# A change to a kernel

A Trainium2 kernel in raw Bass. Each change is traced through the code before it is run; then its result is given, and at the end why.

## The inputs

From the reference program:

~~~python
kernel_name = 'mk_decoder_preln_d4_seqx_r8_7ec63b'
~~~

The reference program's inputs, by name, type and shape:

~~~text
x: float32 [1, 1024, 128]
ctx_1024: float32 [1, 6404, 128]
mask_BxS2_bf1: bool [1, 6404]
mask_Bx1x1xS2_ik0: int32 [1, 1, 1, 6404]
L0_attn_W_Q: float32 [128, 128]
L0_attn_W_K: float32 [128, 128]
L0_attn_W_V: float32 [128, 128]
L0_attn_W_O: float32 [128, 128]
L0_xattn_Wq: float32 [128, 1024]
L0_xattn_bq: float32 [1024]
L0_xattn_Wk: float32 [128, 1024]
L0_xattn_bk: float32 [1024]
L0_xattn_Wv: float32 [128, 1024]
L0_xattn_bv: float32 [1024]
L0_xattn_Wo: float32 [1024, 128]
L0_xattn_bo: float32 [128]
L0_ffn_w1_w: float32 [512, 128]
L0_ffn_w1_s: float32 [512]
L0_ffn_w2_w: float32 [512, 128]
L0_ffn_w2_s: float32 [512]
L0_ffn_h1_w: float32 [512, 512]
L0_ffn_h1_s: float32 [512]
L0_ffn_h2_w: float32 [512, 512]
L0_ffn_h2_s: float32 [512]
L0_ffn_w3_w: float32 [128, 512]
L0_ffn_w3_s: float32 [128]
L1_attn_Wq: float32 [128, 1024]
L1_attn_bq: float32 [1024]
L1_attn_Wk: float32 [128, 1024]
L1_attn_bk: float32 [1024]
L1_attn_Wv: float32 [128, 1024]
L1_attn_bv: float32 [1024]
L1_attn_Wo: float32 [1024, 128]
L1_attn_bo: float32 [128]
L1_xattn_Wq: float32 [128, 128]
L1_xattn_Wkv: float32 [128, 256]
L1_ffn_W1: float32 [512, 128]
L1_ffn_b1: float32 [512]
L1_ffn_W2: float32 [128, 512]
L1_ffn_b2: float32 [128]
L2_attn_W_in: float32 [192, 128]
L2_attn_W_gate: float32 [192, 128]
L2_attn_conv_w: float32 [192, 1, 4]
L2_attn_conv_b: float32 [192]
L2_attn_W_out: float32 [128, 192]
L2_attn_rg_in_w: float32 [192, 192]
L2_attn_rg_in_b: float32 [192]
L2_attn_rg_gate_w: float32 [192, 192]
L2_attn_rg_gate_b: float32 [192]
L2_attn_forget_lambda: float32 [192]
L2_attn_mlp_gate_w: float32 [192, 128]
L2_attn_mlp_up_w: float32 [192, 128]
L2_attn_mlp_down_w: float32 [128, 192]
L2_attn_norm1_w: float32 [128]
L2_attn_norm2_w: float32 [128]
L2_xattn_Wq: float32 [128, 128]
L2_xattn_Wk: float32 [128, 128]
L2_xattn_Wv: float32 [128, 128]
L2_xattn_Wo: float32 [128, 128]
L2_ffn_sim_matrix: float32 [128, 16]
L2_ffn_gates: float32 [16]
L2_ffn_q_proj: float32 [16, 128, 128]
L2_ffn_k_proj: float32 [16, 128, 128]
L2_ffn_v_proj: float32 [16, 128, 128]
L2_ffn_o_proj: float32 [16, 128, 128]
L3_attn_W_Q: float32 [8, 16, 16]
L3_attn_W_K: float32 [8, 16, 16]
L3_attn_W_V: float32 [8, 16, 16]
L3_attn_W_G: float32 [128, 128]
L3_attn_W_O: float32 [128, 128]
L3_attn_gn_weight: float32 [128]
L3_attn_gn_bias: float32 [128]
L3_xattn_Wq: float32 [128, 128]
L3_xattn_bq: float32 [128]
L3_xattn_Wk: float32 [128, 128]
L3_xattn_bk: float32 [128]
L3_xattn_Wv: float32 [128, 128]
L3_xattn_bv: float32 [128]
L3_xattn_Wo: float32 [128, 128]
L3_xattn_bo: float32 [128]
L3_ffn_gate: float32 [128, 8]
L3_ffn_experts_w1: float32 [8, 128, 512]
L3_ffn_experts_w2: float32 [8, 512, 128]
L3_ffn_experts_w3: float32 [8, 128, 512]
~~~

## The kernel

This version passes the check below. Parts that the changes do not touch are left out, as marked.

~~~python
from contextlib import ExitStack
import math
import numpy as np
import concourse.bass as bass
from concourse import mybir
F32 = mybir.dt.float32
BF16 = mybir.dt.bfloat16
I32 = mybir.dt.int32
U32 = mybir.dt.uint32
ALU = mybir.AluOpType
ACT = mybir.ActivationFunctionType
AX = mybir.AxisListType.X
D = 128
S = 1024
HALF = 512
TOK_TILES = S // 128
CHUNK = 512
# ... lines 18 to 22 left out
class Signal:
    def __init__(self, sem):
        self.sem, self.n, self.base = sem, 0, 0
    def up(self):
        self.n += 1
        return self.sem, 1
# ... lines 29 to 31 left out
    def at(self, k):
        assert k > 0
        return self.sem, self.base + k
# ... lines 35 to 37 left out
    def all(self):
        return self.sem, self.n
class Kernel:
    def __init__(self, nc, ctx):
        self.nc, self.ctx, self.semaphores, self.idle, self.tiles = nc, ctx, {}, [], 0
        self.ps = ctx.enter_context(nc.psum_tensor("ps", [128, 8, HALF], F32))
    def named(self, name):
        if name not in self.semaphores:
            self.semaphores[name] = self.idle.pop(0) if self.idle else Signal(self.ctx.enter_context(self.nc.semaphore(f"{name}_{self.tiles}")))
# ... lines 47 to 55 left out
    def tile(self, stack, name, shape, dt=F32):
        self.tiles += 1
        return stack.enter_context(self.nc.sbuf_tensor(f"{name}_{self.tiles}", list(shape), dt))
    def load(self, stack, arrived, name, src, shape=None, dt=F32):
# ... lines 60 to 62 left out
    def barrier(self, *landed):
        for sig in landed:
            self.nc.sync.wait_ge(*sig.all())
        self.nc.all_engine_barrier()
def layer_norm(k, src, dst, tmp, center=True, weight=None, after=None):
    nc, ps, C = k.nc, k.ps, k.consts
# ... lines 69 to 71 left out
    def pe():
        if center:
            for h, sl in enumerate(HALVES):
                if after:
                    nc.tensor.wait_ge(*after[h])
                nc.tensor.matmul(ps[:, h, :], lhsT=C.mean[:], rhs=src[:, sl], start=True, stop=True).then_inc(*mean_done.up())
        for h, sl in enumerate(HALVES):
            nc.tensor.wait_ge(*squared.at(h + 1))
            nc.tensor.matmul(ps[:, 2 + h, :], lhsT=C.mean[:], rhs=tmp[:, sl], start=True, stop=True).then_inc(*var_done.up())
    def act():
# ... lines 82 to 87 left out
        for h, sl in enumerate(HALVES):
            nc.scalar.wait_ge(*var_done.at(h + 1))
            nc.scalar.activation(tmp[:, sl], ps[:, 2 + h, :], ACT.Sqrt, bias=C.eps[:, 0:1]).then_inc(*rooted.up())
# ... lines 91 to 107 left out
def ffn_ternary_gated(k, io, X, stack):
    nc, ps = k.nc, k.ps
    F = io["L0_ffn_w1_w"].shape[1]
    T = F // 128
    arrived, gate_mm, gated, up_mm, upped, one_mm, first, two_mm, second, down_mm, x_added = k(
# ... lines 113 to 121 left out
    for e in (nc.tensor, nc.scalar, nc.vector):
        e.wait_ge(*arrived.all())
    def pe():
# ... lines 125 to 142 left out
        for half, sl in enumerate(HALVES):
            nc.tensor.wait_ge(*first.at((half + 1) * T))
# ... lines 145 to 153 left out
    def act():
        for half, sl in enumerate(HALVES):
            for m in range(T):
                nc.scalar.wait_ge(*gate_mm.at(half * T + m + 1))
                nc.scalar.activation(a[:, m, sl], ps[:, 4 + m, :], ACT.Silu, scale=s1[:, m:m + 1]).then_inc(*gated.up())
        for half, sl in enumerate(HALVES):
            for m in range(T):
                nc.scalar.wait_ge(*one_mm.at(half * T + m + 1))
                nc.scalar.activation(b[:, m, sl], ps[:, 4 - 4 * half + m, :], ACT.Gelu, scale=t1[:, m:m + 1]).then_inc(*first.up())
        for half, sl in enumerate(HALVES):
            for m in range(T):
                nc.scalar.wait_ge(*two_mm.at(half * T + m + 1))
                nc.scalar.activation(a[:, m, sl], ps[:, 4 - 4 * half + m, :], ACT.Gelu, scale=t2[:, m:m + 1]).then_inc(*second.up())
# ... lines 167 to 178 left out
def ternary(k, arrived, w, work, s, bank, name):
    nc, ps = k.nc, k.ps
    summed, mean_of, ternarized = k(name + "_summed", name + "_mean", name + "_step")
    n = w.shape[-1]
    def pe():
        nc.tensor.wait_ge(*summed.at(1))
        nc.tensor.matmul(ps[:, bank, 0:1], lhsT=k.consts.mean[:], rhs=s[:, 0:1], start=True, stop=True).then_inc(*mean_of.up())
# ... lines 186 to 204 left out
def ffn_ternary_gelu(k, io, X, stack):
    nc, ps = k.nc, k.ps
# ... lines 207 to 217 left out
    nc.scalar.wait_ge(*arrived.all())
    first = ternary(k, arrived.all(), w1[:], work[:, 0, :], s[:, 0, :], 4, "w1")
    second = ternary(k, arrived.all(), w2[:].rearrange("p k n -> p (k n)"), work[:, 1, :], s[:, 1, :], 5, "w2")
    def pe():
        nc.tensor.wait_ge(*first)
# ... lines 223 to 232 left out
    def act():
        for half, sl in enumerate(HALVES):
            for m in range(T):
                nc.scalar.wait_ge(*hid_mm.at(half * T + m + 1))
                nc.scalar.activation(a[:, m, sl], ps[:, 4 - 4 * half + m, :], ACT.Gelu, bias=b1[:, m:m + 1]).then_inc(*hidden.up())
# ... lines 238 to 244 left out
def recurrent_block(k, io, X, stack):
    nc, ps = k.nc, k.ps
# ... lines 247 to 264 left out
    for e in (nc.tensor, nc.scalar, nc.vector):
        e.wait_ge(*arrived.all())
    def decay_act():
        nc.scalar.activation(c[:, 0, :], lam[:], ACT.Abs).then_inc(*softplus.up())
        nc.scalar.wait_ge(*softplus.at(1))
        nc.scalar.activation(c[:, 0, :], c[:, 0, :], ACT.Exp, scale=-1.0).then_inc(*softplus.up())
        nc.scalar.wait_ge(*softplus.at(2))
        nc.scalar.activation(c[:, 0, :], c[:, 0, :], ACT.Ln, bias=1.0).then_inc(*softplus.up())
# ... lines 273 to 303 left out
    def gates_act():
# ... lines 305 to 312 left out
        for half, sl in enumerate(HALVES):
            for m in range(T):
                nc.scalar.wait_ge(*rg_mm.at(2 * half + m + 1))
                nc.scalar.activation(rg[:, m, sl], ps[0:R, 4 + 2 * half + m, :], ACT.Sigmoid, bias=gate_b[:, m:m + 1]).then_inc(*rg_done.up())
        for half, sl in enumerate(HALVES):
            for m in range(T):
                nc.scalar.wait_ge(*ig_mm.at(2 * half + m + 1))
                nc.scalar.activation(ig[:, m, sl], ps[0:R, 2 * half + m, :], ACT.Sigmoid, bias=in_b[:, m:m + 1]).then_inc(*ig_done.up())
        nc.scalar.wait_ge(*decay_set.at(2))
        nc.scalar.wait_ge(*rg_done.at(4))
        for m in range(T):
            nc.scalar.activation(rg[:, m, :], rg[:, m, :], ACT.Exp, scale=c[:, 1, m:m + 1]).then_inc(*decayed.up())
# ... lines 325 to 327 left out
        for m in range(T):
            nc.scalar.wait_ge(*beta_step.at(m + 1))
            nc.scalar.activation(t1[:, m, :], t1[:, m, :], ACT.Sqrt, scale=-1.0, bias=k.consts.one_eps[0:R, 0:1]).then_inc(*beta_set.up())
# ... lines 331 to 400 left out
    nc, ps = k.nc, k.ps
# ... lines 402 to 423 left out
def spread_rows(k, rows, sel, n, dst, after):
    nc, ps = k.nc, k.ps
    spread_mm, spread = k("spread_mm", "spread")
    def pe():
        for mark in after:
            nc.tensor.wait_ge(*mark)
        for m in range(n):
            for h, sl in enumerate(HALVES):
# ... lines 432 to 434 left out
                nc.tensor.matmul(ps[:, 4 + i % 4, :], lhsT=sel[:, m, :], rhs=rows[:, sl], start=True, stop=True).then_inc(*spread_mm.up())
# ... lines 436 to 444 left out
def ffn_experts(k, io, X, stack):
    nc, ps = k.nc, k.ps
# ... lines 447 to 458 left out
    top, both = k.tile(stack, "top", [128, TOK_TILES, 8]), k.tile(stack, "both", [128, TOK_TILES, 2])
# ... lines 460 to 475 left out
    def route_pe():
        nc.tensor.wait_ge(*gate_in.all())
# ... lines 478 to 573 left out
    nc, ps = k.nc, k.ps
# ... lines 575 to 596 left out
def cosformer(k, io, X, stack):
    nc, ps = k.nc, k.ps
# ... lines 599 to 623 left out
    def constants():
# ... lines 625 to 628 left out
        p.memset(zero_row[:], 0.0).then_inc(*made.up())
        p.wait_ge(*made.at(1))
# ... lines 631 to 637 left out
        copied.then_inc(*made.up())
        for half, sl in enumerate(HALVES):
            nc.tensor.wait_ge(*made.at(2))
# ... lines 641 to 647 left out
    def pe():
# ... lines 649 to 716 left out
        nc.tensor.wait_ge(*arrived.all())
# ... lines 718 to 746 left out
    def act():
# ... lines 748 to 752 left out
        def relate(p, x, dst, bias, b, sig):
# ... lines 754 to 756 left out
            nc.scalar.activation(dst[:, p % 2, :], ps[:, b:b + 2, :].rearrange("p a n -> p (a n)"), ACT.Relu, bias=bias[:, p:p + 1]).then_inc(*sig.up())
        nc.scalar.wait_ge(*arrived.all())
# ... lines 759 to 780 left out
    def dve():
# ... lines 782 to 795 left out
        def scale(p):
# ... lines 797 to 807 left out
        nc.vector.wait_ge(*arrived.all())
# ... lines 809 to 840 left out
def retention(k, io, X, stack):
    nc, ps = k.nc, k.ps
# ... lines 843 to 857 left out
    rows, mine = k.tile(stack, "set_rows", [128, 4, 2]), k.tile(stack, "mine", [128, 2])
    group, mask = k.tile(stack, "group", [128, 8, 16]), k.tile(stack, "mask", [128, HALF])
    zero_row = k.tile(stack, "zero_row", [1, HALF], BF16)
    def constants():
# ... lines 862 to 866 left out
        p.memset(zero_row[:], 0.0).then_inc(*made.up())
        p.wait_ge(*made.at(1))
        p.affine_select(out=rows[:], in_=rows[:], compare_op=ALU.is_ge, fill=0.0, base=0, pattern=[[-32, 4], [-16, 2]], channel_multiplier=1)
        p.affine_select(out=group[:], in_=group[:], compare_op=ALU.is_ge, fill=0.0, base=0, pattern=[[-16, 8], [0, 16]], channel_multiplier=1)
        p.affine_select(out=mask[:, 0:128], in_=mask[:, 0:128], compare_op=ALU.is_ge, fill=0.0, base=0, pattern=[[1, 128]], channel_multiplier=-1).then_inc(*made.up())
        p.wait_ge(*made.at(2))
        p.affine_select(out=rows[:], in_=rows[:], compare_op=ALU.is_ge, fill=0.0, base=15, pattern=[[32, 4], [16, 2]], channel_multiplier=-1)
        p.affine_select(out=group[:], in_=group[:], compare_op=ALU.is_ge, fill=0.0, base=15, pattern=[[16, 8], [0, 16]], channel_multiplier=-1).then_inc(*made.up())
        v.wait_ge(*made.at(3))
        v.tensor_reduce(mine[:], rows[:].rearrange("p a g -> p g a"), AX, ALU.add).then_inc(*sets_ready.up())
    constants()
    normed = layer_norm(k, X, h, tmp)
    def project_pe():
        nc.tensor.wait_ge(*arrived.all())
        nc.tensor.wait_ge(*made.at(3))
# ... lines 882 to 892 left out
    def project_dve():
        nc.vector.wait_ge(*arrived.all())
# ... lines 895 to 908 left out
    def project_act():
        nc.scalar.wait_ge(*made.at(3))
# ... lines 911 to 979 left out
    def act():
# ... lines 981 to 986 left out
        def root(half):
            nc.scalar.wait_ge(*squares_mm.at(half + 1))
            nc.scalar.activation(sq[:, HALVES[half]], ps[:, 6, :], ACT.Sqrt, bias=k.consts.eps[:, 0:1]).then_inc(*rooted.up())
# ... lines 990 to 1004 left out
    def dve():
# ... lines 1006 to 1019 left out
        for n in range(len(units)):
            if diagonal(n):
# ... lines 1022 to 1024 left out
                nc.vector.tensor_tensor(Pr[:, n % 8, :, 0:width(n)], ps[:, 2 * (n % 3):2 * (n % 3) + 2, 0:width(n)],
                                        mask[:, 0:width(n)].unsqueeze(1).to_broadcast([128, 2, width(n)]), ALU.mult).then_inc(*taken_dve.up())
# ... lines 1027 to 1039 left out
def softmax_heads(k, Q, K, values, dv, O, heads, causal, heads_in, stack):
    nc, ps = k.nc, k.ps
# ... lines 1042 to 1063 left out
    def pe():
        for n in range(N + 3):
# ... lines 1066 to 1076 left out
            if 0 <= m < N:
                nc.tensor.wait_ge(*exp_done.at(m + 1))
                for c, count in groups_of(m):
# ... lines 1080 to 1082 left out
                    for j in range(count):
                        t = 4 * c + j
                        mm = nc.tensor.transpose(ps[:, 4 + c, j * 128:(j + 1) * 128], Pq[:, m % 4, t * 128:(t + 1) * 128], k.consts.ident[:])
# ... lines 1086 to 1096 left out
    def copies(e, op, on, n, done):
        for c, count in groups_of(n):
            if on_act(n, c) == on:
# ... lines 1100 to 1102 left out
                op(PT[:, n % 2, c * HALF:c * HALF + count * 128], ps[:, 4 + c, 0:count * 128]).then_inc(*done.up())
    def act():
        for n in range(N + 2):
            if n < N:
# ... lines 1107 to 1111 left out
                nc.scalar.activation(Pq[:, n % 4, 0:width], scores, ACT.Exp, bias=st[:, n % 4, 0:1], accum_out=st[:, n % 4, 1:2]).then_inc(*exp_done.up())
            if n >= 2:
                copies(nc.scalar, nc.scalar.copy, True, n - 2, act_turned)
    def dve():
        for n in range(N + 3):
            if n < N:
# ... lines 1118 to 1120 left out
                if causal:
                    nc.vector.tensor_tensor(scores[:, width - 128:width], scores[:, width - 128:width], k.consts.below[:], ALU.add).then_inc(*shaded.up())
# ... lines 1123 to 1141 left out
class SmallCausal:
    def __init__(self, k, stack):
        nc = k.nc
        made, reduced, self.ready = k("sets_made", "sets_reduced", "sets_ready")
        rows, first = k.tile(stack, "set_rows", [128, 4, 4]), k.tile(stack, "set_first", [128, 4, 4])
        block = k.tile(stack, "set_block", [128, 4, 32])
        self.mine, self.at, self.but = (k.tile(stack, n, [128, 4]) for n in ("mine", "at", "but"))
        self.pick, self.spread = k.tile(stack, "pick", [128, 4, 128]), k.tile(stack, "spread", [128, 4, 4, 32])
        p = nc.gpsimd
        for t in (rows, block):
            p.memset(t[:], 1.0)
        p.memset(first[:], 0.0)
        p.memset(self.pick[:], 0.0)
        p.memset(self.spread[:], 0.0).then_inc(*made.up())
        p.wait_ge(*made.at(1))
        p.affine_select(out=first[:], in_=first[:], compare_op=ALU.not_equal, fill=1.0, base=0, pattern=[[-32, 4], [-8, 4]], channel_multiplier=1)
        p.affine_select(out=rows[:], in_=rows[:], compare_op=ALU.is_ge, fill=0.0, base=0, pattern=[[-32, 4], [-8, 4]], channel_multiplier=1)
        p.affine_select(out=block[:], in_=block[:], compare_op=ALU.is_ge, fill=0.0, base=0, pattern=[[-32, 4], [0, 32]], channel_multiplier=1).then_inc(*made.up())
# ... lines 1160 to 1166 stand in the diff
        v.wait_ge(*reduced.at(1))
        v.tensor_scalar(self.but[:], self.at[:], -1.0, 1.0, ALU.mult, ALU.add)
        for g in range(4):
            v.tensor_scalar(self.pick[:, g, 8 * g:128], k.consts.ident[:, 0:128 - 8 * g], self.mine[:, 0:1], None, ALU.mult)
            last = v.tensor_scalar(self.spread[:, g, :, 8 * g:8 * g + 8], block[:, :, 0:8], self.at[:, 1:2], None, ALU.mult)
        last.then_inc(*self.ready.up())
def causal_attention(k, io, X, stack):
    nc, ps = k.nc, k.ps
    H, d = 16, 8
    arrived, ones_set, qk_mm, rotating, q_set, q16_set, k_set, k16_set = k(
        "weights", "ones_set", "qk_mm", "rotating", "q_set", "q16_set", "k_set", "k16_set")
    maxima_mm, shaded, reduced, negated, turned, rows_set, scored, exp_done, selected, weighed, out_copied, zeroed = k(
        "maxima_mm", "shaded", "reduced", "negated", "turned", "rows_set", "scored", "exp_done", "selected", "weighed", "out_copied", "zeroed")
    sums_mm, inverted, heads_mm, scaled, out_mm, x_added = k("sums_mm", "sums_inverted", "heads_mm", "scaled", "out_mm", "x_added")
    names = ("W_V", "W_Q", "W_Q_turned", "W_K", "W_K_turned", "W_O")
    w = {n: k.load(stack, arrived, n, io["L0_attn_" + n]) for n in names}
    with ExitStack() as early:
        table = {n: k.load(early, arrived, n, io["rope_" + n]) for n in ("q_cos", "q_sin", "k_cos", "k_sin")}
        rotated_k, by_sin = k.tile(early, "rotated_k", [D, S]), k.tile(early, "by_sin", [D, 2, HALF])
    Oc, On, inverse = k.tile(stack, "Oc", [128, 2, 4, HALF]), k.tile(stack, "On", [128, 2, HALF]), k.tile(stack, "inverse", [128, 2, HALF])
    h, tmp = k.tile(stack, "h", [D, S]), k.tile(stack, "tmp", [D, S])
    V = k.tile(stack, "V", [128, TOK_TILES, H, d + 1])
    Qz, Kz = k.tile(stack, "Qz", [128, 4, S]), k.tile(stack, "Kz", [128, 4, S])
    Q16, K16 = k.tile(stack, "Q16", [128, 4, S], BF16), k.tile(stack, "K16", [128, S], BF16)
# ... lines 1191 to 1201 stand in the diff
    row_tile = lambda a: slice(32 * a, 32 * a + 32)
    maxima_units, score_units = [], []
    for b, (c, g) in enumerate(blocks):
        for i in range(4 * c, 4 * c + 4):
            for lo in range(0, 128 * (i + 1), HALF):
                for pair in range(2):
                    n = min(HALF, 128 * (i + 1) - lo)
                    maxima_units.append((b, i, lo, n, pair, lo + n == 128 * (i + 1)))
        for kt in range(4 * c + 4):
# ... lines 1211 to 1217 left out
        ms = m_of[b + 1] if b < 7 else []
        n = len(s_of[b])
        for x in range(0, n, 2):
            if x < n - 2:
                plan += [("maxima", m) for m in ms[len(ms) * x // (n - 2):len(ms) * (x + 2) // (n - 2)]]
            elif b < 7:
                plan.append(("turn", b + 1))
            plan += [("scores", s_of[b][x]), ("scores", s_of[b][x + 1])]
    diagonals_m = [n for n, u in enumerate(maxima_units) if u[5]]
# ... lines 1227 to 1233 stand in the diff
            for n, name in enumerate(("W_Q", "W_Q_turned", "W_K", "W_K_turned")):
                nc.tensor.matmul(ps[:, 4 * half + n, :], lhsT=w[name][:], rhs=h[:, sl], start=True, stop=True).then_inc(*qk_mm.up())
    def project_dve():
        nc.vector.wait_ge(*arrived.all())
        for half, sl in enumerate(HALVES):
            for n, x in enumerate("qk"):
                i = 3 * (2 * half + n)
                nc.vector.wait_ge(*qk_mm.at(4 * half + 2 * n + 2))
                nc.vector.tensor_tensor(raw[x][:, sl], ps[:, 4 * half + 2 * n, :], table[x + "_cos"][:, sl], ALU.mult).then_inc(*rotating.up())
# ... lines 1243 to 1246 left out
                nc.vector.tensor_tensor(raw[x][:, sl], raw[x][:, sl], by_sin[:, n, :], ALU.add).then_inc(*rotating.up())
            nc.vector.wait_ge(*sets.ready.at(1))
            nc.vector.wait_ge(*rotating.at(6 * half + 3))
            for g in range(4):
                nc.vector.tensor_scalar(Qz[:, g, sl], raw["q"][:, sl], sets.mine[:, g:g + 1], None, ALU.mult).then_inc(*q_set.up())
    def project_act():
        nc.scalar.wait_ge(*sets.ready.at(1))
        for half, sl in enumerate(HALVES):
            nc.scalar.wait_ge(*rotating.at(6 * half + 6))
            nc.scalar.copy(K16[:, sl], raw["k"][:, sl]).then_inc(*k16_set.up())
            for g in range(4):
                nc.scalar.wait_ge(*q_set.at(4 * half + g + 1))
                nc.scalar.copy(Q16[:, g, sl], Qz[:, g, sl]).then_inc(*q16_set.up())
                nc.scalar.activation(Kz[:, g, sl], raw["k"][:, sl], ACT.Identity, bias=sets.at[:, spare(g):spare(g) + 1], scale=sets.but[:, spare(g):spare(g) + 1]).then_inc(*k_set.up())
# ... lines 1261 to 1266 stand in the diff
            nc.tensor.wait_ge(*taken[slot])
            taken[slot] = when_free
        def maxima(n, slot):
            b, i, lo, width, pair, _ = maxima_units[n]
            c, g = blocks[b]
            if n == m_of[b][0]:
                nc.tensor.wait_ge(*q16_set.at(4 * c + g + 1))
                nc.tensor.wait_ge(*k16_set.at(c + 1))
            take(slot, reduced.at(n + 1))
# ... lines 1276 to 1279 left out
        def turn(b, slot):
            nc.tensor.wait_ge(*(reduced.at(m_of[b][-1] + 1) if b < 4 else negated.at(b - 3)))
            take(slot, rows_set.at(b + 1))
            for i in range(4):
                mm = nc.tensor.matmul(ps[:, 2 * slot, i * 128:(i + 1) * 128], lhsT=mz[:, blocks[b][1], i].rearrange("p a r -> p (a r)"), rhs=k.consts.ident[:], start=True, stop=True)
# ... lines 1285 to 1317 left out
        spread = sets.spread[:].rearrange("p g a r -> p g (a r)")
        nc.tensor.wait_ge(*zeroed.at(1))
        done = 0
        for u, (kind, n) in enumerate(plan):
# ... lines 1322 to 1325 left out
            else:
# ... lines 1327 to 1333 left out
                if n == last_unit[6] + 12:
                    nc.tensor.wait_ge(*inverted.at(1))
                    gather(0, sets.pick, 6, range(4), True, heads_mm)
# ... lines 1337 to 1342 left out
        gather(1, sets.pick, 2, range(3), False, None)
        gather(1, spread, 0, (3,), True, sums_mm)
        gather(1, sets.pick, 2, (3,), True, heads_mm)
# ... lines 1346 to 1368 left out
    def dve():
        below = k.consts.below[:].unsqueeze(1).to_broadcast([128, 2, 128])
        for u, (kind, n) in enumerate(plan):
            banks = slice(2 * (u % 3), 2 * (u % 3) + 2)
            if kind == "maxima":
# ... lines 1374 to 1383 left out
                last.then_inc(*reduced.up())
                if k.masked and b in (6, 7):
                    x = m_of[b].index(n)
                    if b == 6 and x < k.context.chunks:
                        k.masked.keep()
                    if b == 7 and x % 2 and x // 2 < len(k.masked.spans):
                        k.masked.add_up()
            elif kind == "turn":
                c, g = blocks[n]
                if c == 1:
                    nc.vector.wait_ge(*reduced.at(m_of[n][-1] + 1))
# ... lines 1395 to 1397 left out
        if k.masked:
# ... lines 1399 to 1415 left out
def attention_of_experts(k, io, X, stack):
    nc, ps = k.nc, k.ps
# ... lines 1418 to 1420 left out
     norm_rooted, step, topped, exped, scaled, project_mm, moved, values_turned, values) = k(
# ... lines 1422 to 1450 left out
    for e in (nc.tensor, nc.scalar, nc.vector):
        e.wait_ge(*arrived.all())
    normed = layer_norm(k, X, h, tmp)
    def route_pe():
        nc.tensor.matmul(ps[:, 4, 0:E], lhsT=k.consts.ones[0:1, :], rhs=gates[0:1, :], start=True, stop=True).then_inc(*gates_mm.up())
        nc.tensor.wait_ge(*sim_squared.at(1))
        nc.tensor.matmul(ps[:, 5, 0:E], lhsT=k.consts.mean[:], rhs=g[:, 0, :], start=True, stop=True).then_inc(*sim_mm.up())
# ... lines 1458 to 1465 left out
    def route_act():
# ... lines 1467 to 1473 left out
        nc.scalar.activation(g[:, 1, :], ps[:, 5, 0:E], ACT.Sqrt, scale=float(D)).then_inc(*sim_rooted.up())
# ... lines 1475 to 1554 left out
    def project_act():
        nc.scalar.wait_ge(*project_mm.at(E))
        for n, dst in enumerate((Q, K, Vt)):
            for half, sl in enumerate(HALVES):
                nc.scalar.activation(dst[:, 0, sl], ps[:, 2 * n + half, :], ACT.Copy, scale=1.0 / math.sqrt(D) if n == 0 else 1.0).then_inc(*moved.up())
        for half in range(2):
            nc.scalar.wait_ge(*values_turned.at(half + 1))
            nc.scalar.copy(V[:, 4 * half:4 * half + 4, :], ps[:, 6 + half, :].rearrange("p (j d) -> p j d", d=D)).then_inc(*values.up())
# ... lines 1563 to 1597 left out
def cross_1(k, io, X, stack):
    nc, ps, ctx = k.nc, k.ps, k.context
    scale = 1.0 / math.sqrt(D)
# ... lines 1601 to 1617 left out
    tiles = [(2 * u, 2 * u + 1) for u in range(full // 2)]
# ... lines 1619 to 1627 left out
    def constants():
# ... lines 1629 to 1631 left out
        nc.gpsimd.wait_ge(*ctx.arrived.all())
# ... lines 1633 to 1637 left out
    def query_pe():
        nc.tensor.wait_ge(*arrived.all())
        nc.tensor.transpose(ps[:, 6, 0:128], wk[:], k.consts.ident[:]).then_inc(*turned_mm.up())
# ... lines 1641 to 1656 left out
    def query_dve():
        for half, sl in enumerate(HALVES):
            nc.vector.wait_ge(*absorbed_mm.at(half + 1))
            nc.vector.tensor_scalar(Q[:, sl], ps[:, half, :], scale, None, ALU.mult).then_inc(*query_set.up())
# ... lines 1661 to 1663 left out
    def pe():
# ... lines 1665 to 1683 left out
        def rows(half):
# ... lines 1685 to 1722 left out
        nc.tensor.wait_ge(*ctx.arrived.all())
# ... lines 1724 to 1730 left out
        for n in range(2 * U):
            half, u = n // U, n % U
            if n == 0:
                rows(0)
            scores(n)
            if half == 0:
                for m in range(M + M * u // (U - 3), M + min(M, M * (u + 1) // (U - 3))):
                    maxima(m)
                if u == U - 2:
                    rows(1)
# ... lines 1741 to 1748 left out
    def act():
# ... lines 1750 to 1752 left out
        for n in range(2 * U):
# ... lines 1754 to 1761 left out
            r, count = rows_of(tiles[u][0]), len(tiles[u])
            nc.scalar.activation(Pr[0:r, n % 4, 0:count, :].rearrange("p a n -> p (a n)"), ps[0:r, 2 * (n % 2):2 * (n % 2) + count, :].rearrange("p a n -> p (a n)"),
# ... lines 1764 to 1767 left out
    def pool():
        done = 0
        for n in range(2 * U):
# ... lines 1771 to 1773 left out
            r, count = rows_of(tiles[u][0]), len(tiles[u])
            into, src = Ps[0:r, half, 0:count, :], Pr[0:r, n % 4, 0:count, :]
# ... lines 1776 to 1782 left out
    def dve():
        def maxima(m):
# ... lines 1785 to 1787 left out
            nc.vector.tensor_reduce(red[:, half, i, s:s + 1], ps[:, b:b + 2, :].rearrange("p a n -> p (a n)")[:, 0:n], AX, ALU.max, negate=True).then_inc(*reduced.up())
        def parts(half):
            nc.vector.wait_ge(*reduced.at(M * (half + 1)))
# ... lines 1791 to 1813 left out
class Context:
    def __init__(self, k, io, stack):
# ... lines 1816 to 1819 left out
        self.tiles = -(-self.n_keys // 128)
# ... lines 1821 to 1825 left out
    def tiles_in(self, c):
        return min(TPC, self.tiles - TPC * c)
    def keys_in(self, c):
        return min(CHUNK, self.n_keys - CHUNK * c)
class MaskedContext:
    def __init__(self, k, io, ctx):
        nc = k.nc
        self.k, self.ctx, self.stack, self.early = k, ctx, ExitStack(), ExitStack()
        mask, n, tiles = io["mask_BxS2_bf1"], ctx.n_keys, ctx.tiles
        full, rest = n // 128, n % 128
        self.spread_in, self.tiles_in, self.padded, self.kept, self.dropped, self.added, self.mean_set, self.replaced, self.step, self.counted, self.bias_set = k.keep(
            "mask_spread_in", "mask_tiles_in", "mask_padded", "mask_kept", "mask_dropped", "mask_added", "mask_mean", "mask_replaced", "mask_step", "mask_counted", "mask_bias")
        self.t, self.bias = k.tile(self.stack, "ctx_masked", [128, ctx.padded]), k.tile(self.stack, "key_bias", [128, tiles])
        self.mask, self.drop = (k.tile(self.early, name, [128, ctx.padded], mask.dtype) for name in ("mask", "mask_drop"))
        raw, by_tile = k.tile(self.early, "raw", [tiles, 128], mask.dtype), k.tile(self.early, "by_tile", [tiles, 128])
        self.sums, self.stats = k.tile(self.early, "sums", [128, 8]), k.tile(self.early, "stats", [128, 4])
        self.spans = [(lo, min(2 * CHUNK, n - lo)) for lo in range(0, n, 2 * CHUNK)]
        nc.vector.memset(self.stats[:], 0.0)
        nc.vector.memset(self.mask[:, n:ctx.padded], 1)
        nc.vector.memset(raw[:], 0).then_inc(*self.padded.up())
        nc.scalar.wait_ge(*self.padded.at(1))
        nc.scalar.dma_start(raw[0:full, :], mask[0:full * 128].rearrange("(c n) -> c n", n=128)).then_inc(*self.tiles_in.dma())
# ... lines 1848 to 1855 stand in the diff
        nc.vector.tensor_reduce(self.stats[0:tiles, 0:1], by_tile[:], AX, ALU.add).then_inc(*self.step.up())
# ... lines 1857 to 1872 stand in the diff
        c, v = self.n_kept, self.k.nc.vector
        if c == 0:
            v.wait_ge(*self.ctx.arrived.all())
            v.wait_ge(*self.spread_in.all())
        v.tensor_tensor(self.t[:, self.chunk(c)], self.ctx.t[:, self.chunk(c)], self.mask[:, self.chunk(c)], ALU.mult).then_inc(*self.kept.up())
        self.n_kept += 1
    def add_up(self):
        u, v = self.n_added, self.k.nc.vector
        lo, n = self.spans[u]
        v.wait_ge(*self.kept.at(-(-(lo + n) // CHUNK)))
        v.tensor_reduce(self.sums[:, u:u + 1], self.t[:, lo:lo + n], AX, ALU.add).then_inc(*self.added.up())
        self.n_added += 1
    def mean(self):
        v, U = self.k.nc.vector, len(self.spans)
        v.wait_ge(*self.added.at(U))
        v.tensor_reduce(self.stats[:, 2:3], self.sums[:, 0:U], AX, ALU.add).then_inc(*self.mean_set.up())
        v.wait_ge(*self.mean_set.at(1))
        v.wait_ge(*self.step.at(5))
        v.tensor_tensor(self.stats[:, 3:4], self.stats[:, 2:3], self.stats[:, 1:2], ALU.mult).then_inc(*self.mean_set.up())
    def replace(self):
        c, v = self.n_replaced, self.k.nc.vector
        sl = self.chunk(c)
        if c == 0:
            v.wait_ge(*self.kept.at(self.ctx.chunks))
            v.wait_ge(*self.mean_set.at(2))
            v.wait_ge(*self.dropped.at(1))
        v.scalar_tensor_tensor(self.t[:, sl], self.drop[:, sl], self.stats[:, 3:4], self.t[:, sl], ALU.mult, ALU.add).then_inc(*self.replaced.up())
# ... lines 1900 to 1905 stand in the diff
            self.add_up()
            if self.n_added == len(self.spans):
                self.mean()
        for _ in range(self.n_replaced, self.ctx.chunks):
            self.replace()
        if some:
            self.k.barrier(self.spread_in, self.tiles_in)
        self.early.close()
def cross_0(k, io, X, stack):
    nc, ps, ctx = k.nc, k.ps, k.context
    P, C, KT, d = 8, ctx.chunks, ctx.tiles, 64
    N, LAG = P * C, C + 1
    scale = 1.0 / math.sqrt(d)
    k.masked.left()
    (weights, zeroed, constant_mm, constant_set, reduced, key_mm, value_mm, query_mm, maxima_mm, rows_mm, sums_mm, out_mm, key_set, key_copied, value_set,
     query_set, query_copied, rows_step, rows_set, sums_set, scored, exp_done, weighed, acc_copied, summed0, summed1, inverse_step, x_added) = k(
        "weights", "zeroed", "constant_mm", "constant_set", "reduced", "key_mm", "value_mm", "query_mm", "maxima_mm", "rows_mm", "sums_mm", "out_mm", "key_set",
# ... lines 1923 to 1927 left out
    wo = k.load(stack, weights, "wo", io["L0_xattn_Wo"].rearrange("(k p) n -> p k n", p=128), [128, P, D])
    h = k.tile(stack, "h", [D, S])
    masked, key_bias = k.masked.t, k.masked.bias
# ... lines 1931 to 1946 left out
    for e in (nc.tensor, nc.scalar, nc.vector):
        e.wait_ge(*weights.all())
# ... lines 1949 to 1954 left out
    def taken_off(i, q):
        if i < C and q in by_act:
            return copied.at(len(by_act) * i + by_act.index(q) + 1)
        return reduced.at((8 - len(by_act)) * min(i, C) + (sum(x not in by_act for x in range(q + 1)) if i < C else 8 * (i - C) + q + 1))
    def others_at(g, s):
        return [(item, p) for item, p in ((item, pair_for(g, s, turn, step)) for item, turn, step in
                (("queries", -1, 1), ("rows", C, 1), ("sums", LAG + C, 1), ("output", LAG + C + 2, 2))) if p is not None]
# ... lines 1962 to 1969 left out
    def pe():
# ... lines 1971 to 2015 left out
        def keys_and_values(i, j):
            take_banks(4, *([key_copied.at(i + 1)] if i < N else []), *([value_set.at(j + 1)] if 0 <= j < N else []))
            if i < N:
                p, c = i // C, i % C
                nc.tensor.matmul(ps[:, 4, :], lhsT=wk[:, p * 128:(p + 1) * 128], rhs=masked[:, c * CHUNK:(c + 1) * CHUNK], start=True, stop=True).then_inc(*key_mm.up())
# ... lines 2021 to 2031 left out
        def rows(p):
            take_banks(4, rows_set.at(p + 1))
            nc.tensor.wait_ge(*rows_step.at(3 * p + 3))
            for q in range(8):
                for a in range(2):
                    mm = nc.tensor.matmul(ps[head(a), 4 + q // 4, (q % 4) * 128:(q % 4 + 1) * 128], lhsT=mz[:, q, a, :], rhs=k.consts.ident16[:], start=True, stop=True)
# ... lines 2038 to 2086 left out
    def act():
        def exponential(j, s, half):
# ... lines 2089 to 2097 left out
            nc.scalar.activation(Pr[:, t % 4, half].rearrange("p a n -> p (a n)"), ps[:, 2 * half:2 * half + 2, :].rearrange("p a n -> p (a n)"), ACT.Exp,
                                 bias=key_bias[:, kt:kt + 1]).then_inc(*exp_done.up())
        pair = ps[:, 4:6, :].rearrange("p a n -> p (a n)")
        for g, j, steps in turns():
            for s in range(steps):
# ... lines 2103 to 2112 left out
                if s == 0 and g + 1 < N:
# ... lines 2114 to 2117 left out
                    nc.scalar.activation(Kr[:, i % 16, :], ps[:, 4, :], ACT.Identity, bias=bk[:, i // C:i // C + 1]).then_inc(*key_set.up())
                    if i >= 2:
                        nc.scalar.wait_ge(*maxima_mm.at(8 * (i - 1)))
                    nc.scalar.activation(Kb[:, i % 2, :], ps[:, 4, :], ACT.Identity, bias=bk[:, i // C:i // C + 1]).then_inc(*key_copied.up())
# ... lines 2122 to 2145 left out
    def dve():
# ... lines 2147 to 2155 left out
        both = ps[:, 4:6, :]
# ... lines 2157 to 2168 left out
        for g, j, steps in turns():
            for s in range(steps):
                for q in maxima_at(g, s, steps):
# ... lines 2172 to 2179 left out
                    nc.vector.tensor_reduce(red[:, g // C % 2, q, :, g % C], ps[:, maxima_bank(g, s, steps, q):maxima_bank(g, s, steps, q) + 2, 0:ctx.keys_in(g % C)], AX, ALU.max).then_inc(*reduced.up())
                p = pair_for(g, s, -1, 1)
                if p is not None:
# ... lines 2183 to 2186 left out
                    nc.vector.tensor_scalar(Q[:, p % 3, :], both.rearrange("p a n -> p (a n)"), bq[:, p:p + 1], scale, ALU.add, ALU.mult).then_inc(*query_set.up())
# ... lines 2188 to 2260 left out
        self.k, self.io, self.name, self.softmax, self.masked, self.w, self.bias, self.out = k, io, name, softmax, masked, w, bias, out
        self.H, self.d, self.dv = 16, 8, 9 if softmax else 8
        self.rows = 52 if softmax else 48
# ... lines 2264 to 2280 left out
def small_fetch(k, A, Kp, p, key_in, lo=0, hi=None):
    nc, sl = k.nc, slice(lo, hi or k.context.padded)
    for a in range(2):
        for first, last, t0, t1 in A.term_rows():
            nc.sync.dma_start(Kp[64 * a + first:64 * a + last, p % 3, sl], A.K[t0:t1, 2 * p + a, :, sl]).then_inc(*key_in.dma())
        if A.softmax:
            nc.sync.dma_start(Kp[64 * a + 32:64 * a + 36, p % 3, sl], A.key_rows[:, sl]).then_inc(*key_in.dma())
def small_prepare(k, A, X, Q, Kp, stack):
    nc, ps, ctx, io = k.nc, k.ps, k.context, A.io
    C, T = ctx.chunks, ctx.tiles
    (weights, query_mm, query_out, query_split, query_stored, rows_set, mask_in, spread_in, mask_padded, mask_step, rows_stored, keep_set) = k(
        "weights", "query_mm", "query_out", "query_split", "query_stored", "query_rows", "mask_in", "spread_in", "mask_padded", "mask_step", "rows_stored", "keep_set")
# ... lines 2293 to 2303 left out
    if A.softmax:
        src, fill = A.masked
        full, left = ctx.n_keys // CHUNK, ctx.n_keys % CHUNK
        m, t, raw = k.tile(stack, "mask", [C, CHUNK]), k.tile(stack, "mask_rest", [C, CHUNK]), k.tile(stack, "mask_raw", [C, CHUNK], src.dtype)
# ... lines 2308 to 2310 left out
    def pe():
        nc.tensor.wait_ge(*weights.all())
# ... lines 2313 to 2315 left out
        nc.tensor.wait_ge(*ctx.arrived.all())
# ... lines 2317 to 2341 left out
    def dve():
        def query_parts():
            nc.vector.wait_ge(*weights.all())
            for half, sl in enumerate(HALVES):
                nc.vector.wait_ge(*query_mm.at(half + 1))
                nc.vector.tensor_scalar(Qf[:, sl], ps[:, 4 + half, :], bq[:, 0:1] if A.bias else 0.0, 1.0 / math.sqrt(A.d), ALU.add, ALU.mult).then_inc(*query_out.up())
# ... lines 2348 to 2357 left out
        def mask_rows():
# ... lines 2359 to 2366 left out
            nc.vector.tensor_copy(m[:], raw[:]).then_inc(*mask_step.up())
# ... lines 2368 to 2401 left out
        if A.softmax:
            nc.vector.wait_ge(*spread_in.dmas(1))
# ... lines 2404 to 2411 left out
    def pool():
        if A.softmax:
            nc.gpsimd.memset(raw[:], 0).then_inc(*mask_padded.up())
            nc.gpsimd.memset(spread[:, ctx.n_keys:ctx.padded], 0).then_inc(*mask_padded.up())
            nc.gpsimd.wait_ge(*weights.all())
            nc.gpsimd.tensor_copy(A.V[:, :, :, 8], valid[:, 0:T].unsqueeze(2).to_broadcast([128, T, A.H])).then_inc(*valid_set.up())
    def sp():
# ... lines 2419 to 2427 left out
        if A.softmax:
            nc.sync.wait_ge(*mask_padded.at(2))
            nc.sync.dma_start(raw[0:full, :], src[0:full * CHUNK].rearrange("(c n) -> c n", n=CHUNK)).then_inc(*mask_in.dma())
            nc.sync.dma_start(raw[full:full + 1, 0:left], src[full * CHUNK:ctx.n_keys].unsqueeze(0)).then_inc(*mask_in.dma())
            nc.sync.dma_start(spread[:, 0:ctx.n_keys], src.unsqueeze(0).to_broadcast([128, ctx.n_keys])).then_inc(*spread_in.dma())
# ... lines 2433 to 2440 left out
        for c in range(C):
            store(c)
            if c == 2:
                nc.sync.wait_ge(*query_stored.all())
                for p in range(8):
                    for a in range(2):
                        for first, last, t0, t1 in A.term_rows():
                            nc.sync.dma_start(Q[64 * a + first:64 * a + last, p, :], A.Q[t0:t1, 2 * p + a]).then_inc(*A.query_in.dma())
                if A.softmax:
                    nc.sync.wait_ge(*rows_stored.all())
# ... lines 2451 to 2460 left out
    k.barrier(weights, *([mask_in, spread_in, rows_stored] if A.softmax else []), query_stored, *key_stored, A.query_in)
def small_softmax(k, A, Q, Kp, stack):
    nc, ps, ctx = k.nc, k.ps, k.context
    P, C, KT = 8, ctx.chunks, ctx.tiles
    N, LAG = P * C, C + 1
    scored, exp_done, weighed, maxima_mm, reduced, merged, rows_step, rows_mm, rows_set, out_copied, out_stored0, out_stored1, zeroed = k(
# ... lines 2467 to 2506 left out
    def pe():
# ... lines 2508 to 2512 left out
        def maxima(i, u):
            first, n, b = units(i)[u]
# ... lines 2515 to 2547 left out
        def rows(p):
# ... lines 2549 to 2596 left out
    def dve():
        nc.vector.memset(zero_row[:], 0.0).then_inc(*zeroed.up())
        for g in range(N):
            if g >= 2:
                nc.vector.wait_ge(*merged.at(g - 1))
            for u, (first, n, b) in enumerate(units(g)):
                nc.vector.wait_ge(*maxima_mm.at(unit_number(g, u) + 1))
                nc.vector.tensor_reduce(red_flat[:, g % 2, first:first + n], ps[:, b:b + n, 0:ctx.keys_in(g % C)], AX, ALU.max).then_inc(*reduced.up())
            nc.vector.wait_ge(*reduced.at(unit_number(g + 1, 0)))
# ... lines 2606 to 2625 left out
def small_sigmoid(k, A, Q, Kp, stack):
    nc, ps, ctx = k.nc, k.ps, k.context
    P, KT = 8, ctx.tiles
    T = P * KT
    first = lambda u: 7 * (u // 2) + 4 * (u % 2)
# ... lines 2631 to 2690 left out
    def act():
        done = 0
        for u in range(U):
            n = min(first(u + 1), 4 * T) - first(u)
            nc.scalar.wait_ge(*scored.at(u + 1))
            if u >= 6:
                nc.scalar.wait_ge(*weighed.at((first(u) + n - 1 - 21) // 4 + 1))
# ... lines 2698 to 2712 left out
def small_output(k, A, X, stack):
    nc, ps, io = k.nc, k.ps, A.io
# ... lines 2715 to 2731 left out
    def dve():
# ... lines 2733 to 2735 left out
        nc.vector.wait_ge(*weights.all())
# ... lines 2737 to 2750 left out
    def pe():
        nc.tensor.wait_ge(*weights.all())
# ... lines 2753 to 2778 left out
class Constants:
    def __init__(self, k, stack):
        nc = k.nc
        made, copied = k("made", "copied")
        self.mean, self.ident = k.tile(stack, "mean", [128, 128]), k.tile(stack, "ident", [128, 128])
        self.eps, self.one_eps = k.tile(stack, "eps", [128, 1]), k.tile(stack, "one_eps", [128, 1])
        self.zero = k.tile(stack, "zero", [1, HALF])
        self.ones, self.ones_col, self.ones16 = k.tile(stack, "ones", [1, 128]), k.tile(stack, "ones_col", [128, 1]), k.tile(stack, "ones16", [128, 16])
# ... lines 2787 to 2793 left out
        nc.gpsimd.memset(self.below[:], 0.0).then_inc(*made.up())
        nc.gpsimd.wait_ge(*made.at(1))
        nc.gpsimd.affine_select(out=self.ident[:], in_=self.ident[:], compare_op=ALU.not_equal, fill=1.0, base=0,
                                pattern=[[-1, 128]], channel_multiplier=1).then_inc(*made.up())
# ... lines 2798 to 2801 left out
        nc.vector.wait_ge(*made.at(2))
        nc.vector.tensor_copy(self.ident16[:], self.ident[:]).then_inc(*copied.up())
# ... lines 2804 to 2808 left out
        k.consts = Constants(k, ctx)
        k.context = Context(k, io, ctx) if {1, 4, 7, 10} & set(layers) else None
        k.masked = MaskedContext(k, io, k.context) if 1 in layers else None
# ... lines 2812 to 2874 left out
def tables():
# ... lines 2876 to 2889 left out
    scale = (np.arange(0, d, 2) + 0.4 * d) / (1.4 * d)
# ... lines 2891 to 2913 left out
~~~

## The check

Each version is built for the chip and then run in the instruction-level simulator with its race detector on. The run must end, and the outputs must be finite and agree with the reference within bounds. A version can fail by a data race, a semaphore race, a deadlock, NaN or inf, wrong values, a read of memory that it has not written, or a refusal by the build. The simulator fills memory that was never written with NaN and refuses most reads of bytes that still belong to an earlier tile.

## Change 1, to the kernel above

~~~diff
--- before.py
+++ after.py
@@ -1160,7 +1160,10 @@
         p.wait_ge(*made.at(2))
         p.affine_select(out=rows[:], in_=rows[:], compare_op=ALU.is_ge, fill=0.0, base=7, pattern=[[32, 4], [8, 4]], channel_multiplier=-1)
         p.affine_select(out=block[:], in_=block[:], compare_op=ALU.is_ge, fill=0.0, base=31, pattern=[[32, 4], [0, 32]], channel_multiplier=-1).then_inc(*made.up())
-        v = nc.vector
+        self.k, self.rows, self.first, self.block, self.made, self.reduced = k, rows, first, block, made, reduced
+    def finish(self):
+        k, rows, first, block, made, reduced = self.k, self.rows, self.first, self.block, self.made, self.reduced
+        v = k.nc.vector
         v.wait_ge(*made.at(3))
         v.tensor_reduce(self.mine[:], rows[:].rearrange("p a g -> p g a"), AX, ALU.add)
         v.tensor_reduce(self.at[:], first[:].rearrange("p a g -> p g a"), AX, ALU.add).then_inc(*reduced.up())
@@ -1191,11 +1194,12 @@
     Pr = k.tile(stack, "Pr", [128, 8, 2, HALF])
     mz, red = k.tile(stack, "mz", [128, 4, 4, 4, 32]), k.tile(stack, "red", [128, 2, 2, 4, 4])
     zero_row = k.tile(stack, "zero_row", [1, HALF], BF16)
+    sets = SmallCausal(k, stack)
     nc.gpsimd.memset(V[:, :, :, d:d + 1], 1.0)
     nc.gpsimd.memset(mz[:], 0.0)
     nc.gpsimd.memset(zero_row[:], 0.0).then_inc(*zeroed.up())
-    sets = SmallCausal(k, stack)
     normed = layer_norm(k, X, h, tmp)
+    sets.finish()
     raw = {"q": tmp, "k": rotated_k}
     blocks = [(c, g) for c in range(2) for g in range(4)]
     spare = lambda g: (g + 1) % 4
@@ -1227,7 +1231,12 @@
     diagonals_s = [n for n, u in enumerate(score_units) if u[5]]
     last_unit = [max(s_of[b]) for b in range(8)]
     values = values_by_token(k, h, w["W_V"], H, d, V, [arrived.all(), normed[0], normed[1]])
+    if k.masked:
+        k.masked.count()
     def project_pe():
+        if k.masked:
+            nc.tensor.wait_ge(*k.masked.step.at(4))
+            nc.tensor.wait_ge(*k.masked.bias_set.at(1))
         for half, sl in enumerate(HALVES):
             if half:
                 nc.tensor.wait_ge(*values)
@@ -1261,6 +1270,8 @@
     project_pe()
     project_dve()
     project_act()
+    if k.masked:
+        k.masked.drops()
     def pe():
         taken = [rotating.at(6), rotating.at(6), rotating.at(12)]
         def take(slot, when_free):
@@ -1848,8 +1859,10 @@
         if rest:
             nc.scalar.dma_start(raw[full:full + 1, 0:rest], mask[full * 128:n].unsqueeze(0)).then_inc(*self.tiles_in.dma())
         nc.scalar.dma_start(self.mask[:, 0:n], mask.unsqueeze(0).to_broadcast([128, n])).then_inc(*self.spread_in.dma())
-        nc.scalar.wait_ge(*self.spread_in.all())
-        nc.scalar.activation(self.drop[:], self.mask[:], ACT.Identity, bias=k.consts.ones_col[:, 0:1], scale=-1.0).then_inc(*self.dropped.up())
+        self.raw, self.by_tile, self.n_tiles = raw, by_tile, tiles
+        self.n_kept = self.n_added = self.n_replaced = 0
+    def count(self):
+        k, nc, raw, by_tile, tiles = self.k, self.k.nc, self.raw, self.by_tile, self.n_tiles
         nc.vector.wait_ge(*self.tiles_in.all())
         nc.vector.tensor_scalar(by_tile[:], raw[:], 0.0, None, ALU.not_equal).then_inc(*self.step.up())
         nc.vector.wait_ge(*self.step.at(1))
@@ -1857,16 +1870,19 @@
         nc.vector.wait_ge(*self.step.at(2))
         nc.vector.tensor_scalar(by_tile[:], raw[:], 0.0, MASKED, ALU.is_equal, ALU.mult).then_inc(*self.step.up())
         nc.tensor.wait_ge(*self.step.at(2))
-        nc.tensor.matmul(k.ps[:, 7, 0:1], lhsT=k.consts.mean[:], rhs=self.stats[:, 0:1], start=True, stop=True).then_inc(*self.counted.up())
+        nc.tensor.matmul(k.ps[:, 0, 0:1], lhsT=k.consts.mean[:], rhs=self.stats[:, 0:1], start=True, stop=True).then_inc(*self.counted.up())
         nc.tensor.wait_ge(*self.step.at(3))
-        nc.tensor.transpose(k.ps[:, 6, 0:tiles], by_tile[:], k.consts.ident[0:tiles, 0:tiles]).then_inc(*self.counted.up())
+        nc.tensor.transpose(k.ps[:, 1, 0:tiles], by_tile[:], k.consts.ident[0:tiles, 0:tiles]).then_inc(*self.counted.up())
         nc.vector.wait_ge(*self.counted.at(1))
-        nc.vector.tensor_scalar(self.stats[:, 1:2], k.ps[:, 7, 0:1], float(D), 1.0, ALU.mult, ALU.max).then_inc(*self.step.up())
+        nc.vector.tensor_scalar(self.stats[:, 1:2], k.ps[:, 0, 0:1], float(D), 1.0, ALU.mult, ALU.max).then_inc(*self.step.up())
         nc.vector.wait_ge(*self.step.at(4))
         nc.vector.reciprocal(self.stats[:, 1:2], self.stats[:, 1:2]).then_inc(*self.step.up())
         nc.vector.wait_ge(*self.counted.at(2))
-        nc.vector.tensor_copy(self.bias[:], k.ps[:, 6, 0:tiles]).then_inc(*self.bias_set.up())
-        self.n_kept = self.n_added = self.n_replaced = 0
+        nc.vector.tensor_copy(self.bias[:], k.ps[:, 1, 0:tiles]).then_inc(*self.bias_set.up())
+    def drops(self):
+        k, nc = self.k, self.k.nc
+        nc.scalar.wait_ge(*self.spread_in.all())
+        nc.scalar.activation(self.drop[:], self.mask[:], ACT.Identity, bias=k.consts.ones_col[:, 0:1], scale=-1.0).then_inc(*self.dropped.up())
     def chunk(self, c):
         return slice(c * CHUNK, (c + 1) * CHUNK)
     def keep(self):
@@ -1900,6 +1916,9 @@
         self.n_replaced += 1
     def left(self):
         some = self.n_replaced < self.ctx.chunks
+        if not self.bias_set.n:
+            self.count()
+            self.drops()
         for _ in range(self.n_kept, self.ctx.chunks):
             self.keep()
         for _ in range(self.n_added, len(self.spans)):
~~~

### Trace

1. The diff in order.
- `SmallCausal` splits: Pool work stays in the constructor, Vector work moves to `finish()`. It touches `rows, first, block, mine, at, but, pick, spread` and semaphores `made, reduced, ready`.
- In `causal_attention`, `SmallCausal` now precedes the Pool memsets of `V`, `mz`, `zero_row`. `finish()` follows `layer_norm`.
- `k.masked.count()` runs after `values_by_token`. `project_pe` gains waits on `step.at(4)` and `bias_set.at(1)`.
- `k.masked.drops()` runs after `project_act`.
- `MaskedContext.__init__` keeps only memsets and DMAs. `count` holds the Vector/Tensor chain with PSUM banks 7, 6 changed to 0, 1. `drops` holds the Scalar op.
- `left()` calls both if `bias_set.n` is 0.

2. Pool order. The queue is now the constructor's memsets (`made` 1), selects (2), selects (3), then `V`, `mz`, `zero_row` (`zeroed` 1). Formerly `made.at(3)` on Vector also covered `mz` and `V`. Is that order lost where it matters? Vector writes `mz` later in `dve()`, from the maxima. The printed `pe()` has `nc.tensor.wait_ge(*zeroed.at(1))` before the plan loop, so every maxima matmul follows the memsets. The Vector reductions consume those matmuls' PSUM results, and `reduced` and `negated` come after them. The `mz` memset is therefore ahead of any `mz` write. The turn matmuls, which read `mz`, lie after the same Tensor wait.

3. `V`. The memset covers `V[:, :, :, d:d+1]`, element 8 of each 9. `values_by_token(..., H, d, V, ...)` is handed d=8, and its body is left out. The values are elements 0 to 7, so the bytes are disjoint although the two may now overlap in time. Readers of the ones column are the weighing matmuls in `pe()`, after `zeroed.at(1)`. If the hidden copy wrote all nine elements, the passing ones column would have been overwritten. That closes the byte overlap.

4. `zero_row` and the single increment. `zeroed` sits on the last of three memsets in one Pool queue. The Trainium skill says each Q7 core starts the next instruction only after its own share of the previous one, and completion needs all eight cores. Completion of the third memset therefore implies the first two.

5. `finish()`. It waits `made.at(3)`, reduces `rows` into `mine` and `first` into `at`, and increments `reduced`; it then waits `reduced.at(1)` and writes `but`, `pick`, `spread`. The Pool memsets of `pick` and `spread` precede `made` 1. The last op increments `ready`. Readers are `project_dve` and `project_act`, both waiting `sets.ready.at(1)` and both traced after `finish()`. Can Vector block in `layer_norm` on something behind `finish`? `layer_norm` needs X, the constants and its own signals, none of which come from `finish`. The tiles are still allocated after `zero_row`, so placement does not move. The new attributes `rows, first, block, made, reduced, k` do not replace `mine, at, but, pick, spread, ready`.

6. `count()`, banks 0 and 1. `layer_norm` matmuls write means to `ps[:, h, :]`, banks 0 and 1, and variances to 2 and 3. May Tensor overwrite bank 0 while a mean is still read? `values_by_token` receives `[arrived.all(), normed[0], normed[1]]`, to be waited before its matmuls, and Tensor issues `count`'s matmul behind them. The printed `project_pe` writes banks 0 to 3 for half 0 with no wait of its own after the values, so the same marks already have to free those banks. It waits `values` only for half 1, banks 4 to 7, so the values work lives in 4 to 7 and does not meet banks 0 and 1.

7. `count()`, the chain. Vector: waits `tiles_in`, `by_tile` (step 1), reduce to `stats` column 0 (2), `by_tile` again (3). Tensor: waits step 2, mean matmul to bank 0 (counted 1); waits step 3, transpose to bank 1 (counted 2). Vector: waits counted 1, reads bank 0 (step 4), waits step 4, reciprocal (5), waits counted 2, copies bank 1 (`bias_set` 1). Vector reads bank 0 while Tensor may write bank 1: separate banks, which the Trainium skill (PSUM) says do not collide. Then `project_pe` waits step 4 and `bias_set` 1 before its first matmul into banks 0 and 1. Both reads are complete. No cycle: Vector's part precedes `project_dve`, and Tensor's producers precede the new waits.

8. `count()` inputs. `raw` is memset by Vector with `padded` 1; Scalar waits that before the DMAs; Vector waits `tiles_in.all()`. The `stats` memset precedes `padded` on Vector. Both DMA signals reached their final count in the constructor, so `.all()` taken later gives the same number. `early` is closed only in `left()`.

9. `drops()`. Scalar waits `spread_in.all()`, having waited `padded.at(1)` earlier, so all columns of `mask` are written. Its reader `replace()` waits `dropped.at(1)`. `keep()` reads `mask` too, and read against read of this SBUF tile is harmless. `mean()` waits `step.at(5)`, which `count` issues. The counters `n_kept, n_added, n_replaced` are set in `__init__`, before `keep()` runs in `dve()` at block 6.

10. Waits removed from the start. Tensor formerly reached `layer_norm` after `step.at(3)`, hence after Vector's own constants and its wait for `made.at(2)`. Does `layer_norm` still see `mean` written? `Constants` has `copied` incremented on Vector after `made.at(2)`. `k.masked` may be None, and then the same `layer_norm` runs without that transitive wait. The deciding line is left out; the printed None branch supports separate protection. For Scalar, `padded` still carries Vector's order.

11. `left()`. After `count` in `causal_attention`, `bias_set.n` is at least 1 and nothing is repeated. Without it, a fresh signal has n=0 and both calls run before `keep()`, with `barrier` following because `some` is true.

12. Weighing. The riskiest access is `count`'s matmul into bank 0 with the next write there in `project_pe`; the `normed` marks close it ahead and `step.at(4)`/`bias_set.at(1)` behind. The moved `mz` memset closes with `zeroed.at(1)`. What remains is the unseen constants wait and the exact bytes written by the values copies. The forecast is a pass.

Verdict before the run: it passes the check (chance of passing: 85 in 100).

### Result

The version passed the check.

## Why change 1 passed

A near version failed with a data race:

~~~text
PsumBankConflict: PSUM bank conflict (core 0): DVE READ(ps) and the earlier Activation READ(ps) both use PSUM bank 6, partitions 0-31, and nothing orders them: the earlier instruction is Activation instruction #14 and engine DVE is only synchronized with Activation instructions through #11.
Prior Instruction I-196 : ACT TensorCopy wait:S[value_mm_55]>=7 out=[dt.float32@V_39_set+864:[[1152, 128], [9, 16], [1, 8]]] in=[dt.float32@ps_set+3072:[[4096, 128], [1, 128]]]  update:S[values_55]++1
Current Instruction I-214 : DVE TensorCopy wait:S[mask_counted]>=2 out=[dt.float32@key_bias_15_set:[[51, 128], [1, 51]]] in=[dt.float32@ps_set+3072:[[4096, 128], [1, 51]]]  update:S[mask_bias]++1
~~~

From that version to this one:

~~~diff
--- before.py
+++ after.py
@@ -1879,5 +1879,5 @@
         nc.vector.reciprocal(self.stats[:, 1:2], self.stats[:, 1:2]).then_inc(*self.step.up())
         nc.vector.wait_ge(*self.counted.at(2))
-        nc.vector.tensor_copy(self.bias[:], k.ps[:, 6, 0:tiles]).then_inc(*self.bias_set.up())
+        nc.vector.tensor_copy(self.bias[:], k.ps[:, 1, 0:tiles]).then_inc(*self.bias_set.up())
     def drops(self):
         k, nc = self.k, self.k.nc
~~~

The place where it could break most easily is the PSUM traffic of `count()`, which now runs behind `values_by_token`. Bank 6 is still being read there. The message shows an Activation copy from `ps_set+3072`, which is bank 6 at 512 fp32 per bank, into `V_39_set` at offset 864, token tile 6 at 144 elements per tile.

In the near version `tensor_copy(self.bias[:], k.ps[:, 6, 0:tiles])` put a DVE read on that bank. It waited only for `mask_counted` 2, and DVE was synchronized with Activation through #11, not #14. The rule comes from the message: two engines in one bank and quadrant must be ordered, even for two reads. The Trainium skill's page on PSUM says the same and reports wrong data for colliding reads on trn2.

This version reads `k.ps[:, 1, 0:tiles]`, the bank its `transpose` writes. `nc.vector.wait_ge(*self.counted.at(2))` orders that read after the write. In `project_pe`, `step.at(4)` and `bias_set.at(1)` put both Vector reads, of banks 0 and 1, before the next matmuls there. `values_by_token` is handed `normed[0]` and `normed[1]`, taken here as the end of `layer_norm`'s use of those banks, since the lines that set and wait for them are left out. The near version also read a bank its transpose had not written; the run stopped at the conflict first.

The trace in hindsight. The forecast was right. Steps 6 and 7 decided it: banks 0 and 1 are kept apart from the values work, and the two new Tensor waits release them. One statement in step 5 is false by omission: it names only `project_dve` and `project_act` as readers, but the `gather` calls in `pe()` read `sets.pick` and `sets.spread` on Tensor. They come after `project_pe()` and the maxima, whose wait on `q16_set` follows `q_set`, which Vector increments after the last op of `finish()`, so the forecast is not harmed. 

Step 6 inferred the values banks from `project_pe` and took Tensor's wait on `normed` from the left-out body of `values_by_token`; the message confirms bank 6 only. Step 3 inferred that the values write eight of nine elements; the printed output pattern `[9, 16], [1, 8]` confirms it. Step 10 rested on left-out constants waits and the branch without `k.masked`; in the simulator the pass settles that doubt for this kernel. It says nothing of the chip.

To carry over. When a block that uses PSUM moves behind other work, check every matmul, transpose and evacuating read of it for the same bank, and find the wait that orders each against the bank's neighbours, two reads by different engines included.
